# A change to a kernel

A Trainium2 kernel in raw Bass. Each change is traced through the code before it is run; then its result is given, and at the end why.

## The inputs

The reference program's inputs, by name, type and shape:

~~~text
x: float32 [32, 64, 256]
ctx_1024: float32 [32, 1601, 256]
L0_xattn_Wq: float32 [256, 256]
L0_xattn_Wk: float32 [256, 256]
L0_xattn_Wv: float32 [256, 256]
L0_attn_Wq: float32 [256, 64]
L0_attn_Wk: float32 [256, 64]
L0_attn_Wv: float32 [256, 256]
L0_ffn_w1: float32 [1024, 256]
L0_ffn_conv_w: float32 [1024, 1, 3]
L0_ffn_conv_b: float32 [1024]
L0_ffn_w2: float32 [256, 1024]
L1_xattn_W_kv: float32 [256, 512]
L1_xattn_W_q: float32 [256, 256]
L1_xattn_W_proj: float32 [256, 256]
L1_xattn_b_proj: float32 [256]
L1_attn_Wq: float32 [16, 16, 16]
L1_attn_Wk: float32 [16, 16, 16]
L1_attn_Wv: float32 [16, 16, 16]
L1_attn_W_O: float32 [256, 256]
L1_ffn_router_w: float32 [8, 256]
L1_ffn_gate_w: float32 [8, 1024, 256]
L1_ffn_up_w: float32 [8, 1024, 256]
L1_ffn_down_w: float32 [8, 256, 1024]
~~~

## The kernel

This version passes the check below. Parts that the changes do not touch are left out, as marked.

~~~python
from contextlib import ExitStack
import concourse.bass as bass
from concourse import mybir
ALU = mybir.AluOpType
ACT = mybir.ActivationFunctionType
F32 = mybir.dt.float32
F32R = mybir.dt.float32r
BF16 = mybir.dt.bfloat16
AX = mybir.AxisListType.X
P = 128
B, S, D = 32, 64, 256
NK = 1601
NKP = NK + 1
TILES = B * S // P
KT = D // P
KEY_TILES = -(-NK // P)
LAST_KEYS = NK - (KEY_TILES - 1) * P
HEADS, HD = 16, 16
PAIRS = HEADS // 2
HPT = P // HD
HID = 1024
HT = HID // P
EXPERTS = 8
CHUNK = 512
CHUNKS = B * S // CHUNK
TPC = CHUNK // P
BPC = CHUNK // S
EPS = 1e-5
MASKED = -1e30
MAGIC = 12582912.0
KEY_CHUNKS = [(c, min(512, NK - c)) for c in range(0, NK, 512)]
KEY_CHUNKS_EVEN = [(c, min(512, NKP - c)) for c in range(0, NKP, 512)]
MAX_UNITS = 2 * PAIRS
K_PIECES = [("k", o, c) for o in range(KT) for c in range(len(KEY_CHUNKS_EVEN))]
V_PIECES = [("v", t, min(t + 2, KEY_TILES)) for t in range(0, KEY_TILES, 2)]
PIECES = K_PIECES + V_PIECES
PIECE_AFTER = (0, 2, 4, 6, 8, 10, 12, 14, 15)
PROBS = 3
QUARTERS = 4
HPQ = HEADS // QUARTERS
WEIGHTS = dict(sq=64, sk=64, sv=D, ck=D, cv=D, cq=D, cp=D, hq=P, hk=P, hv=P, router=EXPERTS)
def keys_of(t):
    return P if t < KEY_TILES - 1 else LAST_KEYS
class Tally:
    def __init__(self, **per):
        self.base, self.done, self.trip, self.per = 0, 0, None, per
        self.rate = 0
    def up(self, n=1):
        self.done += n
        return self.now()
    def now(self, less=0):
        fixed = self.base + self.done - less
        return fixed if self.trip is None else self.trip * self.rate + fixed
    def enter(self, phase, trip, first=0):
        self.rate = self.per.get(phase, 0)
        self.base, self.done, self.trip = self.base + self.done - first * self.rate, 0, trip
    def leave(self, phase, trips, first=0):
        assert self.done == self.rate, (phase, self.done, self.rate)
        self.base, self.done, self.trip = self.base + (first + trips) * self.rate, 0, None
def build(nc, io, out):
    ctx = ExitStack()
    with ctx:
        def sb(name, shape, dt=F32):
            return ctx.enter_context(nc.sbuf_tensor(name, shape, dt))
        def sem(name):
            return ctx.enter_context(nc.semaphore(name))
# ... lines 67 to 76 left out
        ident = sb("ident", [P, P])
# ... lines 78 to 82 left out
        causal = sb("causal", [P, P])
        neghalf = sb("neghalf", [P, 1])
        eps = sb("eps", [P, 1])
        carrier_g = sb("carrier_g", [P, HT])
        carrier_v = sb("carrier_v", [P, 1])
        rank = sb("rank", [P, EXPERTS])
        xn = sb("xn", [P, D])
        xnT = sb("xnT", [P, KT, P])
        big = sb("big", [P, 4096])
        w = {n: sb("w_" + n, [P, KT, width]) for n, width in WEIGHTS.items()}
        fold = sb("fold", [P, KT, D])
        vout = sb("vout", [P, KT, D])
# ... lines 95 to 100 left out
        stat = sb("stat", [P, 6])
        mv = sb("mv", [P, 2])
        rstd = sb("rstd", [P, 2])
        small = sb("small", [P, 96])
        mpart = sb("mpart", [P, PAIRS, 2])
        m8 = sb("m8", [P, 40])
        sh8 = sb("sh8", [40, 2, P], BF16)
        attn_ch = sb("attn_ch", [P, KT, P])
        PS = ctx.enter_context(nc.psum_tensor("PS", [P, 8 * 512], F32))
        def bank(n, width=512, rows=slice(0, P), at=0):
            return PS[rows, 512 * n + at:512 * n + at + width]
        ctxTv = ctxT[:, :, :].rearrange("p b (k n) -> p b k n", k=KT)
        kTv = kT[:, :, :].rearrange("p b (k n) -> p b k n", k=KT)
        ctxNf = ctxN[:, :, :, :].rearrange("p b t n -> p (b t n)")
        probsA = big[:, 0:NK]
        probsAT = big[:, 1664:1664 + KEY_TILES * P].rearrange("p (t q) -> p t q", q=P)
        qkT = big[:, 3328:3584].rearrange("p (k t) -> p k t", k=KT)
        qk_s = kT[0:64, 0, 0:256]
        v_s = kT[:, 0, 256:512]
        s_s = kT[:, 0, 512:640]
        p_s = kT[:, 0, 640:768]
        pT_s = kT[:, 0, 768:896]
# ... lines 123 to 139 left out
        s4_nmax = [small[:, 44 + 4 * n:48 + 4 * n] for n in range(2)]
        s4_sum = [small[:, 52 + 4 * n:56 + 4 * n] for n in range(2)]
        s4_inv = [small[:, 60 + 4 * n:64 + 4 * n] for n in range(2)]
        cat = sb("cat", [P, D])
        gates = sb("gates", [P, TILES, EXPERTS])
        weighed_sb = sb("weighed", [P, D])
        xnTall = big[:, :].rearrange("p (k t) -> p k t", k=KT)
# ... lines 147 to 151 left out
        rsmall = qbd[:, 0, 0, :]
        S_ = {n: sem(n) for n in """
            weights_in consts_ready ctxT_in ctxN_in ctxB0_in ctxB1_in expert0_in expert1_in out_stored
            vec_step pool_step act_step ln_var ln_rstd xn_ready xn_ps xnT_ready
            fold_ps fold_ready tern_sum tern_ps
            qk_ps qk_ready scores_ps nmax_ready probsA_ready pT_ps pT_ready av_ps att_ready attT_ps attT_ready outA_ps x_done
            qkv_ps qkv_ready ss_ps snmax_ready sp_ready spT_ps spT_ready so_ps
# ... lines 159 to 167 left out
        NCONST = 22
# ... lines 169 to 177 left out
        WEIGHTS_IN = 16 * len(loads)
        XDONE_A = 2 * TILES
        XDONE_F = XDONE_A + TILES
        XDONE_B = XDONE_F + 3 * TILES
        XNT_READY_B = 4 * TILES
        @block.sync
        def _(sp):
            for dst, src in loads:
                sp.dma_start(dst, src).then_inc(s.weights_in, 16)
            def pair_of(src, i):
                return src[bass.ds(2 * i, 2), :, :].rearrange("b p n -> p b n")
            sp.dma_start(ctxT[:, :, :], pair_of(io["ctxT"], 0)).then_inc(s.ctxT_in, 16)
            sp.wait_ge(s.fold_ps, 2)
            nkeys = ctxN[:, :, :, :].rearrange("p b t n -> p b (t n)")
            sp.dma_start(nkeys, pair_of(io["ctxN"], 0)).then_inc(s.ctxN_in, 16)
            with sp.Fori(1, TILES) as i:
                sp.wait_ge(s.scores_ps, i)
                sp.dma_start(ctxT[:, :, :], pair_of(io["ctxT"], i)).then_inc(s.ctxT_in, 16)
                sp.wait_ge(s.av_ps, i)
                sp.dma_start(nkeys, pair_of(io["ctxN"], i)).then_inc(s.ctxN_in, 16)
            sp.wait_ge(s.scores_ps, TILES)
            for n in range(2):
                sp.dma_start(ctxT[:, n, :], io["ctxT"][n, :, :]).then_inc((s.ctxB0_in, s.ctxB1_in)[n], 16)
            with sp.Fori(1, TILES) as i:
                for n in range(2):
                    sp.wait_ge(s.proj_ps, i * (2 * len(PIECES)) + (n - 1) * len(PIECES))
                    sp.dma_start(ctxT[:, n, :], io["ctxT"][bass.ds(2 * i + n, 1), :, :].rearrange("b p n -> (b p) n"))\
                      .then_inc((s.ctxB0_in, s.ctxB1_in)[n], 16)
            sp.wait_ge(s.proj_ps, B * len(PIECES))
            sp.dma_start(expert_w[0], io["experts"][0, :, :]).then_inc(s.expert0_in, 16)
            sp.wait_ge(s.x_done, XDONE_B)
            sp.dma_start(expert_w[1], io["experts"][1, :, :]).then_inc(s.expert1_in, 16)
            with sp.Fori(1, EXPERTS // 2) as i:
                for n in range(2):
                    sp.wait_ge(s.eo_ps, i * (2 * CHUNKS * TPC) + (n - 1) * CHUNKS * TPC)
                    sp.dma_start(expert_w[n], io["experts"][bass.ds(2 * i + n, 1), :, :].rearrange("e p n -> (e p) n"))\
                      .then_inc((s.expert0_in, s.expert1_in)[n], 16)
            sp.wait_ge(s.eo_added, EXPERTS * CHUNKS * TPC)
            sp.dma_start(out, x[:, :, :]).then_inc(s.out_stored, 16)
            sp.wait_ge(s.out_stored, 16)
        @block.gpsimd
        def _(g):
# ... lines 220 to 241 left out
                            pattern=[[HD, HPT]], channel_multiplier=-1).then_inc(s.consts_ready, 1)
            g.wait_ge(s.consts_ready, 21)
            g.memset(causal[S:P, 0:S], MASKED).then_inc(s.consts_ready, 1)
            def rsqrt():
                g.wait_ge(s.ln_var, var.up())
                g.tensor_tensor(rstd[:, 0:1], mv[:, 1:2], eps[:, :], ALU.add).then_inc(s.pool_step, 1)
                g.wait_ge(s.pool_step, step.up())
                g.tensor_tensor(rstd[:, 1:2], rstd[:, 0:1], neghalf[:, :], ALU.pow).then_inc(s.ln_rstd, 1)
            def enter(phase, i, first=0):
                for t in (step, var):
                    t.enter(phase, i, first)
            def leave(phase, n, first=0):
                for t in (step, var):
                    t.leave(phase, n, first)
            with g.Fori(0, TILES) as i:
                enter("A", i)
                rsqrt()
                rsqrt()
            leave("A", TILES)
            hsc = Tally(F=HT)
            with g.Fori(0, CHUNKS) as c:
                enter("F", c)
# ... lines 264 to 281 left out
            def round_keys(n):
                g.wait_ge(s.proj_sb, psb.up(len(PIECES)))
                g.tensor_tensor(carrier_g[:, 0:1], eps[:, :], eps[:, :], ALU.add)
                g.tensor_copy(kTr[:, :, :], kTv[:, n, :, :]).then_inc(s.kTr_ready, 1)
            def spread_queries(b):
                for to, done in ((qbdr, s.qbdr_ready), (qbd, s.qbd_ready)):
                    g.tensor_tensor(to[:, b, :, :].rearrange("p a (h q) -> p a h q", h=HPT),
                                    qT[:, :, None, b * S:b * S + S].broadcast_to([P, KT, HPT, S]),
                                    head_of[:, None, :, None].broadcast_to([P, KT, HPT, S]), ALU.mult).then_inc(done, 1)
            def finish():
                rsqrt()
                g.wait_ge(s.sqkv_ready, sqk.up(3))
                for q in range(QUARTERS):
                    a, h = divmod(q * HPQ, HPT)
                    if q >= 2:
                        g.wait_ge(s.s4_ps, s4p.up())
                    g.tensor_tensor(skbd[q % 2], skT[:, a, None, :].broadcast_to([P, HPQ, P]),
                                    head_of[:, h:h + HPQ, None].broadcast_to([P, HPQ, P]), ALU.mult).then_inc(s.skbd_ready, 1)
                s4p.up(2)
# ... lines 301 to 332 left out
            with g.Fori(0, TILES) as i:
                enter("M", i)
                xt.enter("M", i)
                rsqrt()
                g.wait_ge(s.xnT_ready, XNT_READY_B + xt.up())
                g.tensor_copy(xnTall[:, :, bass.ds(i * P, P)], xnT[:, :, :]).then_inc(s.xT_all, 1)
        @block.scalar
        def _(act):
            names = dict(xn_ps=dict(A=2, B=2, M=1), qk_ps=dict(A=1), nmax=dict(A=1), attT=dict(A=1), qkv=dict(A=1),
                         snmax=dict(A=1), spT=dict(A=1),
                         xqT=dict(F=TPC), rows=dict(F=2), conv=dict(F=HT),
                         proj=dict(B=2 * len(PIECES)), sc=dict(B=2 * KEY_TILES), pv=dict(B=2 * KEY_TILES),
                         qB=dict(B=1), sqkv=dict(B=1), s4=dict(B=QUARTERS), p4T=dict(B=QUARTERS), qbd=dict(B=2))
            T = {k: Tally(**v) for k, v in names.items()}
            def enter(phase, i, first=0):
                for t in T.values():
                    t.enter(phase, i, first)
            def leave(phase, n, first=0):
                for t in T.values():
                    t.leave(phase, n, first)
            def copy_xnT(at=0):
                act.wait_ge(s.xn_ps, T["xn_ps"].up())
                act.copy(xnT[:, :, :].rearrange("p k t -> p (k t)"), bank(at, 256)).then_inc(s.xnT_ready, 1)
            act.wait_ge(s.consts_ready, NCONST)
            act.copy(identb[:, :], ident[:, :]).then_inc(s.consts_ready, 1)
            act.wait_ge(s.fold_ps, 1)
            act.copy(fold[:, :, :].rearrange("p k n -> p (k n)"), bank(0)).then_inc(s.fold_ready, 1)
            act.wait_ge(s.fold_ps, 2)
            act.copy(vout[:, :, :].rearrange("p k n -> p (k n)"), bank(1)).then_inc(s.fold_ready, 1)
            with act.Fori(0, TILES) as i:
                enter("A", i)
                copy_xnT()
                act.wait_ge(s.qk_ps, T["qk_ps"].up())
                act.copy(qkT.rearrange("p k t -> p (k t)"), bank(1, 256)).then_inc(s.qk_ready, 1)
                act.wait_ge(s.nmax_ready, T["nmax"].up())
                act.activation(probsA, PS[:, 2048:2048 + NK], ACT.Exp, bias=small[:, 1:2], scale=1 / 16,
                               accum_out=small[:, 2:3]).then_inc(s.probsA_ready, 1)
                act.wait_ge(s.attT_ps, T["attT"].up())
                act.copy(xnT[:, :, :].rearrange("p k t -> p (k t)"), bank(0, 256)).then_inc(s.attT_ready, 1)
                copy_xnT()
                act.wait_ge(s.qkv_ps, T["qkv"].up())
                act.copy(qk_s, bank(1, 256, slice(0, 64))).then_inc(s.qkv_ready, 1)
                act.copy(v_s, bank(2, 256)).then_inc(s.qkv_ready, 1)
                act.wait_ge(s.snmax_ready, T["snmax"].up())
                act.activation(p_s, s_s, ACT.Exp, bias=small[:, 5:6], scale=1 / 8,
                               accum_out=small[:, 6:7]).then_inc(s.sp_ready, 1)
                act.wait_ge(s.spT_ps, T["spT"].up())
                act.copy(pT_s, bank(4, P)).then_inc(s.spT_ready, 1)
            leave("A", TILES)
            with act.Fori(0, CHUNKS) as c:
                enter("F", c)
                for k in range(TPC):
# ... lines 385 to 408 left out
            def finish(g):
                if g == 2:
                    copy_xnT(7)
                if g == 3:
                    act.wait_ge(s.sqkv_ps, T["sqkv"].up())
                    act.copy(sqT.rearrange("p k t -> p (k t)"), bank(7, 256)).then_inc(s.sqkv_ready, 1)
                    act.copy(skT.rearrange("p k t -> p (k t)"), bank(7, 256, at=256)).then_inc(s.sqkv_ready, 1)
                    act.copy(v4, bank(6, 256)).then_inc(s.sqkv_ready, 1)
                if g in (5, 7, 9, 11):
                    n = (g - 5) // 2 % 2
                    act.wait_ge(s.s4_masked, T["s4"].up())
                    for k in range(HPQ):
                        act.activation(s4[n][:, k, :], s4[n][:, k, :], ACT.Exp, bias=s4_nmax[n][:, k:k + 1], scale=HD ** -0.5,
                                       accum_out=s4_sum[n][:, k:k + 1]).then_inc(s.p4_ready, 1)
                if g in (6, 8, 10, 12):
                    act.wait_ge(s.p4T_ps, T["p4T"].up())
                    act.copy(p4T.rearrange("p h t -> p (h t)"), bank(7)).then_inc(s.p4T_ready, 1)
            def prepare(g):
                if g == 19:
                    copy_xnT(7)
                if g == 20:
                    act.wait_ge(s.qB_ps, T["qB"].up())
                    act.mul(qT.rearrange("p k t -> p (k t)"), bank(7, 256), HD ** -0.5).then_inc(s.qB_ready, 1)
# ... lines 432 to 478 left out
                    act.activation(silu_g[n % 2], bank(n % 2), ACT.Silu).then_inc(s.silu_g_ready, 1)
        @block.tensor
        def _(pe):
            names = dict(xn=dict(A=2, B=2, M=1), xnT=dict(A=2, B=2, M=1), qk=dict(A=1), probsA=dict(A=1), pT=dict(A=4),
                         att=dict(A=1), attT=dict(A=1), qkv=dict(A=2), sp=dict(A=1), spT=dict(A=1),
                         xq=dict(F=TPC), xqT=dict(F=TPC), diag=dict(F=2), h_scaled=dict(F=HT), hmax=dict(F=1), hq=dict(F=HT),
                         psb=dict(B=2 * len(PIECES)), mx=dict(B=2 * MAX_UNITS), m8=dict(B=2), shift=dict(B=4),
# ... lines 486 to 489 left out
            T = {k: Tally(**v) for k, v in names.items()}
            def enter(phase, i, first=0):
                for t in T.values():
                    t.enter(phase, i, first)
            def leave(phase, n, first=0):
                for t in T.values():
                    t.leave(phase, n, first)
# ... lines 497 to 508 left out
            pe.wait_ge(s.fold_ready, 2)
            def transpose_xn(to=0):
                pe.wait_ge(s.xn_ready, T["xn"].up())
                for k in range(KT):
                    mm = pe.transpose(bank(to, P, at=k * P), xn[:, k * P:k * P + P], ident[:, :])
                mm.then_inc(s.xn_ps, 1)
            with pe.Fori(0, TILES) as i:
                enter("A", i)
                transpose_xn()
                pe.wait_ge(s.xnT_ready, T["xnT"].up())
                for o in range(KT):
                    for k in range(KT):
                        mm = pe.matmul(bank(1, P, at=o * P), fold[:, k, o * P:o * P + P], xnT[:, k, :], start=k == 0, stop=k == KT - 1)
                mm.then_inc(s.qk_ps, 1)
                pe.wait_ge(s.qk_ready, T["qk"].up())
                pe.wait_ge(s.ctxT_in, T["ctx"].up(16))
                for n, (c, width) in enumerate(KEY_CHUNKS):
                    for k in range(KT):
                        for b in range(2):
                            mm = pe.matmul(bank(4 + n, width, slice(b * S, b * S + S)), qkT[:, k, b * S:b * S + S],
                                           ctxTv[:, b, k, c:c + width], start=k == 0, stop=k == KT - 1)
                mm.then_inc(s.scores_ps, 1)
                pe.wait_ge(s.probsA_ready, T["probsA"].up())
                for t in range(KEY_TILES):
                    mm = pe.transpose(bank(t // 4, P, slice(0, keys_of(t)), (t % 4) * P), probsA[:, t * P:t * P + keys_of(t)], ident[:, :])
                    if t % 4 == 3 or t == KEY_TILES - 1:
                        mm.then_inc(s.pT_ps, 1)
                pe.wait_ge(s.ctxN_in, T["ctx"].now())
                for t in range(KEY_TILES):
                    if t % 4 == 0:
                        pe.wait_ge(s.pT_ready, T["pT"].up())
                    rows = slice(0, keys_of(t))
                    for b in range(2):
                        mm = pe.matmul(bank(4, D, slice(b * S, b * S + S)), probsAT[rows, t, b * S:b * S + S], ctxN[rows, b, t, :],
                                       start=t == 0, stop=t == KEY_TILES - 1)
                mm.then_inc(s.av_ps, 1)
                pe.wait_ge(s.att_ready, T["att"].up())
                for k in range(KT):
                    mm = pe.transpose(bank(0, P, at=k * P), xn[:, k * P:k * P + P], ident[:, :])
                mm.then_inc(s.attT_ps, 1)
                pe.wait_ge(s.attT_ready, T["attT"].up())
                for k in range(KT):
                    mm = pe.matmul(bank(1, D), xnT[:, k, :], vout[:, k, :], start=k == 0, stop=k == KT - 1)
                mm.then_inc(s.outA_ps, 1)
                transpose_xn()
                pe.wait_ge(s.xnT_ready, T["xnT"].up())
                for n, m in enumerate(("sq", "sk")):
                    for k in range(KT):
                        pe.matmul(bank(1, P, slice(0, 64), n * P), w[m][:, k, :], xnT[:, k, :], start=k == 0, stop=k == KT - 1)
                for k in range(KT):
                    mm = pe.matmul(bank(2, D), xnT[:, k, :], w["sv"][:, k, :], start=k == 0, stop=k == KT - 1)
                mm.then_inc(s.qkv_ps, 1)
                pe.wait_ge(s.qkv_ready, T["qkv"].up(2))
                pe.matmul(bank(3, P), qk_s[:, 0:P], qk_s[:, P:2 * P], start=True, stop=True).then_inc(s.ss_ps, 1)
                pe.wait_ge(s.sp_ready, T["sp"].up())
                pe.transpose(bank(4, P), p_s, ident[:, :]).then_inc(s.spT_ps, 1)
                pe.wait_ge(s.spT_ready, T["spT"].up())
                pe.matmul(bank(5, D), pT_s, v_s, start=True, stop=True).then_inc(s.so_ps, 1)
                T["x_done"].up(2)
            leave("A", TILES)
            with pe.Fori(0, CHUNKS) as c:
                enter("F", c)
                for k in range(TPC):
# ... lines 572 to 635 left out
            def weigh(n, t):
                rows = slice(0, keys_of(t))
                pe.wait_ge(s.pr_ready, T["pr"].up())
                for g in range(KT):
                    for j in range(4):
                        mm = pe.matmul(bank(4, P, slice(32 * j, 32 * j + 32), g * P), ctxN[rows, n, t, g * P + 32 * j:g * P + 32 * j + 32],
                                       probs[rows, t % PROBS, (4 * g + j) * P:(4 * g + j) * P + P],
                                       start=t == 0 and g == 0, stop=t == KEY_TILES - 1, skip_group_check=True)
                mm.then_inc(s.pv_done, 1)
# ... lines 645 to 708 left out
            def prepare(g):
                if g == 19:
                    transpose_xn(7)
                if g == 20:
                    pe.wait_ge(s.xnT_ready, T["xnT"].up())
                    for o in range(KT):
                        for k in range(KT):
                            mm = pe.matmul(bank(7, P, at=o * P), w["cq"][:, k, o * P:o * P + P], xnT[:, k, :], start=k == 0, stop=k == KT - 1)
                    mm.then_inc(s.qB_ps, 1)
# ... lines 718 to 759 left out
            def pe_pair(first, last):
                for n in range(2):
                    pe_batch(n, first, last)
                T["ctxB"].up(16)
# ... lines 764 to 823 left out
        def _(v):
# ... lines 825 to 831 left out
            T = {k: Tally(**q) for k, q in names.items()}
            def enter(phase, i, first=0):
                for t in T.values():
                    t.enter(phase, i, first)
            def leave(phase, n, first=0):
                for t in T.values():
                    t.leave(phase, n, first)
            def own():
                return T["step"].up()
            def layer_norm(xi):
                moments(xi)
                return normalize(xi)
            def moments(xi):
                v.bn_stats(stat[:, :], xi).then_inc(s.vec_step, 1)
                v.wait_ge(s.vec_step, own())
                v.tensor_copy(carrier_v[:, :], eps[:, :])
                v.bn_aggr(mv[:, :], stat[:, :]).then_inc(s.ln_var, 1)
            def normalize(xi):
                v.wait_ge(s.ln_rstd, T["rstd"].up())
                return v.tensor_scalar(xn[:, :], xi, mv[:, 0:1], rstd[:, 1:2], ALU.subtract, ALU.mult)
            def diagonals(at):
                for k in range(TPC):
                    ins = v.tensor_scalar(diag[:, k, :], ident[:, :], small[:, at + k:at + k + 1], None, ALU.mult)
                    if k < TPC - 1:
                        ins.then_inc(s.vec_step, 1)
                T["step"].up(TPC - 1)
                ins.then_inc(s.diag_ready, 1)
            def side_taps(j):
                acc = hacc[j % 2].rearrange("p (b t) -> p b t", b=BPC)
                v.wait_ge(s.conv_mid, T["mid"].up())
                v.scalar_tensor_tensor(acc, hpad[j % 3][:, :, 0:S], convw[:, j, 0:1], acc, ALU.mult, ALU.add).then_inc(s.vec_step, 1)
                v.wait_ge(s.vec_step, own())
                v.scalar_tensor_tensor(acc, hpad[j % 3][:, :, 2:S + 2], convw[:, j, 2:3], acc, ALU.mult, ALU.add).then_inc(s.conv_done, 1)
# ... lines 865 to 878 left out
            for n, (r, q) in enumerate(((w1_raw, w1q), (w2_raw, w2q))):
# ... lines 880 to 882 left out
                v.wait_ge(s.vec_step, own())
                v.tensor_scalar(q[:, :, :].rearrange("p a n -> p (a n)"), r, -1.0, None, ALU.max).then_inc(s.vec_step, 1)
                v.wait_ge(s.vec_step, own())
            with v.Fori(0, TILES) as i:
                enter("A", i)
                xi = x[:, bass.ds(i, 1), :].rearrange("p a n -> p (a n)")
                layer_norm(xi).then_inc(s.xn_ready, 1)
                v.wait_ge(s.scores_ps, T["scores"].up())
                v.tensor_reduce(small[:, 0:1], PS[:, 2048:2048 + NK], AX, ALU.max).then_inc(s.vec_step, 1)
                v.wait_ge(s.vec_step, own())
                v.tensor_scalar(small[:, 1:2], small[:, 0:1], -1 / 16, None, ALU.mult).then_inc(s.nmax_ready, 1)
                for q in range(4):
                    v.wait_ge(s.pT_ps, T["pT"].up())
                    if q < 3:
                        v.tensor_copy(probsAT[:, 4 * q:4 * q + 4, :].rearrange("p t q -> p (t q)"), bank(q)).then_inc(s.pT_ready, 1)
                    else:
                        v.tensor_copy(probsAT[0:LAST_KEYS, 12, :], bank(3, P, slice(0, LAST_KEYS))).then_inc(s.pT_ready, 1)
                v.wait_ge(s.probsA_ready, T["probsA"].up())
                v.reciprocal(small[:, 3:4], small[:, 2:3]).then_inc(s.vec_step, 1)
                v.wait_ge(s.vec_step, own())
                v.wait_ge(s.av_ps, T["av"].up())
                v.tensor_scalar(xn[:, :], bank(4, D), small[:, 3:4], None, ALU.mult).then_inc(s.att_ready, 1)
                v.wait_ge(s.outA_ps, T["outA"].up())
                v.tensor_tensor(xi, bank(1, D), xi, ALU.add).then_inc(s.x_done, 1)
                v.wait_ge(s.x_done, T["x_done"].up())
                v.tensor_copy(carrier_v[:, :], eps[:, :])
                layer_norm(xi).then_inc(s.xn_ready, 1)
                v.wait_ge(s.ss_ps, T["ss"].up())
                v.tensor_tensor(s_s, bank(3, P), causal[:, :], ALU.add).then_inc(s.vec_step, 1)
                v.wait_ge(s.vec_step, own())
                v.tensor_reduce(small[:, 4:5], s_s, AX, ALU.max).then_inc(s.vec_step, 1)
                v.wait_ge(s.vec_step, own())
                v.tensor_scalar(small[:, 5:6], small[:, 4:5], -1 / 8, None, ALU.mult).then_inc(s.snmax_ready, 1)
                v.wait_ge(s.sp_ready, T["sp"].up())
                v.reciprocal(small[:, 7:8], small[:, 6:7]).then_inc(s.vec_step, 1)
                v.wait_ge(s.vec_step, own())
                v.wait_ge(s.so_ps, T["so"].up())
                v.scalar_tensor_tensor(xi, bank(5, D), small[:, 7:8], xi, ALU.mult, ALU.add).then_inc(s.x_done, 1)
                T["x_done"].up()
            leave("A", TILES)
            for n in range(3):
                v.memset(hpad[n], 0.0).then_inc(s.vec_step, 1)
            v.wait_ge(s.vec_step, T["step"].up(3))
# ... lines 926 to 1015 left out
            def finish(g, xi):
                if g == 0:
                    v.wait_ge(s.po_ps, T["po"].up())
                    v.tensor_tensor(xi, bank(7, D), xi, ALU.add).then_inc(s.vec_step, 1)
                    v.wait_ge(s.vec_step, own())
                    v.tensor_tensor(xi, xi, bias_p[:, :], ALU.add).then_inc(s.x_done, 1)
                    v.wait_ge(s.x_done, T["x_done"].up())
                    v.tensor_copy(carrier_v[:, :], eps[:, :])
                    moments(xi)
                if g == 1:
                    normalize(xi).then_inc(s.xn_ready, 1)
                if g in (4, 6, 8, 10):
                    q = (g - 4) // 2
                    if q >= 2:
                        v.wait_ge(s.p4T_ps, T["p4T"].up())
                    v.wait_ge(s.s4_ps, T["s4"].up())
                    v.tensor_tensor(s4[q % 2], bank(6).rearrange("p (h t) -> p h t", h=HPQ),
                                    causal[:, None, :].broadcast_to([P, HPQ, P]), ALU.add).then_inc(s.vec_step, 1)
                    v.wait_ge(s.vec_step, own())
                    v.tensor_reduce(s4_max, s4[q % 2], AX, ALU.max).then_inc(s.vec_step, 1)
                    v.wait_ge(s.vec_step, own())
                    v.tensor_scalar(s4_nmax[q % 2], s4_max, -(HD ** -0.5), None, ALU.mult).then_inc(s.s4_masked, 1)
                if g in (7, 9, 11, 13):
                    q = (g - 7) // 2
                    v.wait_ge(s.p4_ready, T["p4"].up(HPQ))
                    v.reciprocal(s4_inv[q % 2], s4_sum[q % 2]).then_inc(s.vec_step, 1)
                    v.wait_ge(s.vec_step, own())
                    v.wait_ge(s.o4_ps, T["o4"].up())
                    v.tensor_tensor(cat[:, q * HPQ * HD:(q + 1) * HPQ * HD].rearrange("p (h e) -> p h e", h=HPQ),
                                    bank(5, HPQ * HD).rearrange("p (h e) -> p h e", h=HPQ),
                                    s4_inv[q % 2][:, :, None].broadcast_to([P, HPQ, HD]), ALU.mult).then_inc(s.cat_ready, 1)
                if g == 15:
                    T["p4T"].up(2)
                    v.wait_ge(s.wo_ps, T["wo"].up())
                    for b in range(2):
                        rows = slice(b * S, b * S + S)
                        v.tensor_tensor(xi[rows, :], bank(5 + b, D, rows), xi[rows, :], ALU.add).then_inc(s.x_done, 1)
                    T["x_done"].up(2)
            def prepare(g, xi):
                if g == 17:
                    moments(xi)
                if g == 18:
                    normalize(xi).then_inc(s.xn_ready, 1)
            def vec_pair(before, after):
                for b in range(2):
                    maxima(b, before is None)
                    for t in range(KEY_TILES):
                        rows = slice(0, keys_of(t))
                        v.wait_ge(s.pr_ready, T["pr"].up())
                        if t == 0:
                            v.tensor_copy(probs_sum[:, :], probs[:, 0, :]).then_inc(s.sum_done, 1)
                        else:
                            v.wait_ge(s.sum_done, T["pr"].now(less=1))
                            v.tensor_tensor(probs_sum[rows, :], probs_sum[rows, :], probs[rows, t % PROBS, :], ALU.add).then_inc(s.sum_done, 1)
                        if before is not None:
                            finish(b * KEY_TILES + t, before)
                        if after is not None:
                            prepare(b * KEY_TILES + t, after)
            def tile_of_x(i):
                return x[:, bass.ds(i, 1), :].rearrange("p a n -> p (a n)")
            prepare(17, x[:, 0, :])
            prepare(18, x[:, 0, :])
            vec_pair(None, x[:, 1, :])
# ... lines 1079 to 1096 left out
            def rows16(at):
                return small[:, at:at + TILES]
            def wide(a):
                return a[:, :, None].broadcast_to([P, TILES, EXPERTS])
# ... lines 1101 to 1162 left out
def kernel(**inputs):
# ... lines 1164 to 1168 left out
    def rows(m):
        return np.ascontiguousarray(m.reshape(-1, P, m.shape[-1]).transpose(1, 0, 2))
    def by_head(m):
        out = np.zeros((P, KT, P), m.dtype)
        for h in range(HEADS):
            r = (h % HPT) * HD
            out[r:r + HD, h // HPT, r:r + HD] = m[h]
        return out
# ... lines 1177 to 1204 left out
    for name, m in arrays.items():
        fed[f"in_{name}"] = np.ascontiguousarray(m)
        io[name] = nc.dram_tensor(f"in_{name}", m.shape, mb.dt.from_np(m.dtype), kind="ExternalInput").ap()
    out = nc.dram_tensor("out", (P, TILES, D), F32, kind="ExternalOutput").ap()
# ... lines 1209 to 1212 left out
~~~

## The check

Each version is built for the chip and then run in the instruction-level simulator with its race detector on. The run must end, and the outputs must be finite and agree with the reference within bounds. A version can fail by a data race, a semaphore race, a deadlock, NaN or inf, wrong values, a read of memory that it has not written, or a refusal by the build. The simulator fills memory that was never written with NaN and refuses most reads of bytes that still belong to an earlier tile.

## Change 1, to the kernel above

~~~diff
--- before.py
+++ after.py
@@ -87,6 +87,7 @@
         carrier_v = sb("carrier_v", [P, 1])
         rank = sb("rank", [P, EXPERTS])
         xn = sb("xn", [P, D])
+        cat = sb("cat", [P, D])
         xnT = sb("xnT", [P, KT, P])
         big = sb("big", [P, 4096])
         w = {n: sb("w_" + n, [P, KT, width]) for n, width in WEIGHTS.items()}
@@ -101,6 +102,9 @@
         stat = sb("stat", [P, 6])
         mv = sb("mv", [P, 2])
         rstd = sb("rstd", [P, 2])
+        stat_s = sb("stat_s", [P, 6])
+        mv_s = sb("mv_s", [P, 2])
+        rstd_s = sb("rstd_s", [P, 2])
         small = sb("small", [P, 96])
         mpart = sb("mpart", [P, PAIRS, 2])
         m8 = sb("m8", [P, 40])
@@ -115,6 +119,10 @@
         probsA = big[:, 0:NK]
         probsAT = big[:, 1664:1664 + KEY_TILES * P].rearrange("p (t q) -> p t q", q=P)
         qkT = big[:, 3328:3584].rearrange("p (k t) -> p k t", k=KT)
+        att = cat[:, :]
+        attT = attn_ch
+        xs = big[:, 3584:3840]
+        xsT = big[:, 3840:4096].rearrange("p (k t) -> p k t", k=KT)
         qk_s = kT[0:64, 0, 0:256]
         v_s = kT[:, 0, 256:512]
         s_s = kT[:, 0, 512:640]
@@ -140,7 +148,6 @@
         s4_nmax = [small[:, 44 + 4 * n:48 + 4 * n] for n in range(2)]
         s4_sum = [small[:, 52 + 4 * n:56 + 4 * n] for n in range(2)]
         s4_inv = [small[:, 60 + 4 * n:64 + 4 * n] for n in range(2)]
-        cat = sb("cat", [P, D])
         gates = sb("gates", [P, TILES, EXPERTS])
         weighed_sb = sb("weighed", [P, D])
         xnTall = big[:, :].rearrange("p (k t) -> p k t", k=KT)
@@ -152,7 +159,7 @@
         rsmall = qbd[:, 0, 0, :]
         S_ = {n: sem(n) for n in """
             weights_in consts_ready ctxT_in ctxN_in ctxB0_in ctxB1_in expert0_in expert1_in out_stored
-            vec_step pool_step act_step ln_var ln_rstd xn_ready xn_ps xnT_ready
+            vec_step pool_step ln_var ln_rstd xn_ready xn_ps xnT_ready xs_ready xs_ps xsT_ready
             fold_ps fold_ready tern_sum tern_ps
             qk_ps qk_ready scores_ps nmax_ready probsA_ready pT_ps pT_ready av_ps att_ready attT_ps attT_ready outA_ps x_done
             qkv_ps qkv_ready ss_ps snmax_ready sp_ready spT_ps spT_ready so_ps
@@ -179,7 +186,7 @@
         XDONE_A = 2 * TILES
         XDONE_F = XDONE_A + TILES
         XDONE_B = XDONE_F + 3 * TILES
-        XNT_READY_B = 4 * TILES
+        XNT_READY_B = 3 * TILES
         @block.sync
         def _(sp):
             for dst, src in loads:
@@ -242,7 +249,7 @@
                             pattern=[[HD, HPT]], channel_multiplier=-1).then_inc(s.consts_ready, 1)
             g.wait_ge(s.consts_ready, 21)
             g.memset(causal[S:P, 0:S], MASKED).then_inc(s.consts_ready, 1)
-            def rsqrt():
+            def rsqrt(mv=mv, rstd=rstd):
                 g.wait_ge(s.ln_var, var.up())
                 g.tensor_tensor(rstd[:, 0:1], mv[:, 1:2], eps[:, :], ALU.add).then_inc(s.pool_step, 1)
                 g.wait_ge(s.pool_step, step.up())
@@ -253,11 +260,15 @@
             def leave(phase, n, first=0):
                 for t in (step, var):
                     t.leave(phase, n, first)
-            with g.Fori(0, TILES) as i:
-                enter("A", i)
+            rsqrt()
+            rsqrt()
+            with g.Fori(1, TILES - 1) as i:
+                enter("A", i, 1)
+                rsqrt(mv_s, rstd_s)
                 rsqrt()
-                rsqrt()
-            leave("A", TILES)
+            leave("A", TILES - 2, 1)
+            rsqrt(mv_s, rstd_s)
+            rsqrt(mv_s, rstd_s)
             hsc = Tally(F=HT)
             with g.Fori(0, CHUNKS) as c:
                 enter("F", c)
@@ -338,7 +349,7 @@
                 g.tensor_copy(xnTall[:, :, bass.ds(i * P, P)], xnT[:, :, :]).then_inc(s.xT_all, 1)
         @block.scalar
         def _(act):
-            names = dict(xn_ps=dict(A=2, B=2, M=1), qk_ps=dict(A=1), nmax=dict(A=1), attT=dict(A=1), qkv=dict(A=1),
+            names = dict(xn_ps=dict(A=1, B=2, M=1), xs_ps=dict(A=1), qk_ps=dict(A=1), nmax=dict(A=1), attT=dict(A=1), qkv=dict(A=1),
                          snmax=dict(A=1), spT=dict(A=1),
                          xqT=dict(F=TPC), rows=dict(F=2), conv=dict(F=HT),
                          proj=dict(B=2 * len(PIECES)), sc=dict(B=2 * KEY_TILES), pv=dict(B=2 * KEY_TILES),
@@ -359,26 +370,52 @@
             act.copy(fold[:, :, :].rearrange("p k n -> p (k n)"), bank(0)).then_inc(s.fold_ready, 1)
             act.wait_ge(s.fold_ps, 2)
             act.copy(vout[:, :, :].rearrange("p k n -> p (k n)"), bank(1)).then_inc(s.fold_ready, 1)
-            with act.Fori(0, TILES) as i:
-                enter("A", i)
-                copy_xnT()
+            def copy_qkT():
                 act.wait_ge(s.qk_ps, T["qk_ps"].up())
-                act.copy(qkT.rearrange("p k t -> p (k t)"), bank(1, 256)).then_inc(s.qk_ready, 1)
+                act.copy(qkT.rearrange("p k t -> p (k t)"), bank(0, 256, at=256)).then_inc(s.qk_ready, 1)
+            def copy_xsT():
+                act.wait_ge(s.xs_ps, T["xs_ps"].up())
+                act.copy(xsT.rearrange("p k t -> p (k t)"), bank(1, 256)).then_inc(s.xsT_ready, 1)
+            def copy_qkv():
+                act.wait_ge(s.qkv_ps, T["qkv"].up())
+                act.copy(qk_s, bank(1, 256, slice(0, 64), 256)).then_inc(s.qkv_ready, 1)
+                act.copy(v_s, bank(2, 256)).then_inc(s.qkv_ready, 1)
+            def exp_s():
+                act.wait_ge(s.snmax_ready, T["snmax"].up())
+                act.activation(p_s, s_s, ACT.Exp, bias=small[:, 5:6], scale=1 / 8,
+                               accum_out=small[:, 6:7]).then_inc(s.sp_ready, 1)
+            def copy_pT_s():
+                act.wait_ge(s.spT_ps, T["spT"].up())
+                act.copy(pT_s, bank(1, P)).then_inc(s.spT_ready, 1)
+            def act_pair_a(first, last):
+                if not first:
+                    copy_xsT()
                 act.wait_ge(s.nmax_ready, T["nmax"].up())
                 act.activation(probsA, PS[:, 2048:2048 + NK], ACT.Exp, bias=small[:, 1:2], scale=1 / 16,
                                accum_out=small[:, 2:3]).then_inc(s.probsA_ready, 1)
+                if not first:
+                    copy_qkv()
+                    exp_s()
+                if not last:
+                    copy_xnT()
+                if not first:
+                    copy_pT_s()
+                if not last:
+                    copy_qkT()
                 act.wait_ge(s.attT_ps, T["attT"].up())
-                act.copy(xnT[:, :, :].rearrange("p k t -> p (k t)"), bank(0, 256)).then_inc(s.attT_ready, 1)
-                copy_xnT()
-                act.wait_ge(s.qkv_ps, T["qkv"].up())
-                act.copy(qk_s, bank(1, 256, slice(0, 64))).then_inc(s.qkv_ready, 1)
-                act.copy(v_s, bank(2, 256)).then_inc(s.qkv_ready, 1)
-                act.wait_ge(s.snmax_ready, T["snmax"].up())
-                act.activation(p_s, s_s, ACT.Exp, bias=small[:, 5:6], scale=1 / 8,
-                               accum_out=small[:, 6:7]).then_inc(s.sp_ready, 1)
-                act.wait_ge(s.spT_ps, T["spT"].up())
-                act.copy(pT_s, bank(4, P)).then_inc(s.spT_ready, 1)
-            leave("A", TILES)
+                act.copy(attT[:, :, :].rearrange("p k t -> p (k t)"), bank(5, 256)).then_inc(s.attT_ready, 1)
+            copy_xnT()
+            copy_qkT()
+            act_pair_a(True, False)
+            with act.Fori(1, TILES - 1) as i:
+                enter("A", i, 1)
+                act_pair_a(False, False)
+            leave("A", TILES - 2, 1)
+            act_pair_a(False, True)
+            copy_xsT()
+            copy_qkv()
+            exp_s()
+            copy_pT_s()
             with act.Fori(0, CHUNKS) as c:
                 enter("F", c)
                 for k in range(TPC):
@@ -479,7 +516,7 @@
                     act.activation(silu_g[n % 2], bank(n % 2), ACT.Silu).then_inc(s.silu_g_ready, 1)
         @block.tensor
         def _(pe):
-            names = dict(xn=dict(A=2, B=2, M=1), xnT=dict(A=2, B=2, M=1), qk=dict(A=1), probsA=dict(A=1), pT=dict(A=4),
+            names = dict(xn=dict(A=1, B=2, M=1), xnT=dict(A=1, B=2, M=1), xs=dict(A=1), xsT=dict(A=1), qk=dict(A=1), probsA=dict(A=1), pT=dict(A=4),
                          att=dict(A=1), attT=dict(A=1), qkv=dict(A=2), sp=dict(A=1), spT=dict(A=1),
                          xq=dict(F=TPC), xqT=dict(F=TPC), diag=dict(F=2), h_scaled=dict(F=HT), hmax=dict(F=1), hq=dict(F=HT),
                          psb=dict(B=2 * len(PIECES)), mx=dict(B=2 * MAX_UNITS), m8=dict(B=2), shift=dict(B=4),
@@ -512,14 +549,36 @@
                 for k in range(KT):
                     mm = pe.transpose(bank(to, P, at=k * P), xn[:, k * P:k * P + P], ident[:, :])
                 mm.then_inc(s.xn_ps, 1)
-            with pe.Fori(0, TILES) as i:
-                enter("A", i)
-                transpose_xn()
+            def queries_a():
                 pe.wait_ge(s.xnT_ready, T["xnT"].up())
                 for o in range(KT):
                     for k in range(KT):
-                        mm = pe.matmul(bank(1, P, at=o * P), fold[:, k, o * P:o * P + P], xnT[:, k, :], start=k == 0, stop=k == KT - 1)
+                        mm = pe.matmul(bank(0, P, at=256 + o * P), fold[:, k, o * P:o * P + P], xnT[:, k, :], start=k == 0, stop=k == KT - 1)
                 mm.then_inc(s.qk_ps, 1)
+            def transpose_xs():
+                pe.wait_ge(s.xs_ready, T["xs"].up())
+                for k in range(KT):
+                    mm = pe.transpose(bank(1, P, at=k * P), xs[:, k * P:k * P + P], ident[:, :])
+                mm.then_inc(s.xs_ps, 1)
+            def project_s():
+                pe.wait_ge(s.xsT_ready, T["xsT"].up())
+                for n, m in enumerate(("sq", "sk")):
+                    for k in range(KT):
+                        pe.matmul(bank(1, P, slice(0, 64), 256 + n * P), w[m][:, k, :], xsT[:, k, :], start=k == 0, stop=k == KT - 1)
+                for k in range(KT):
+                    mm = pe.matmul(bank(2, D), xsT[:, k, :], w["sv"][:, k, :], start=k == 0, stop=k == KT - 1)
+                mm.then_inc(s.qkv_ps, 1)
+            def scores_s():
+                pe.wait_ge(s.qkv_ready, T["qkv"].up(2))
+                pe.matmul(bank(3, P), qk_s[:, 0:P], qk_s[:, P:2 * P], start=True, stop=True).then_inc(s.ss_ps, 1)
+            def transpose_p_s():
+                pe.wait_ge(s.sp_ready, T["sp"].up())
+                pe.transpose(bank(1, P), p_s, ident[:, :]).then_inc(s.spT_ps, 1)
+            def weigh_s():
+                pe.wait_ge(s.spT_ready, T["spT"].up())
+                pe.matmul(bank(2, D, at=256), pT_s, v_s, start=True, stop=True).then_inc(s.so_ps, 1)
+                T["x_done"].up()
+            def pe_pair_a(first, last):
                 pe.wait_ge(s.qk_ready, T["qk"].up())
                 pe.wait_ge(s.ctxT_in, T["ctx"].up(16))
                 for n, (c, width) in enumerate(KEY_CHUNKS):
@@ -528,11 +587,17 @@
                             mm = pe.matmul(bank(4 + n, width, slice(b * S, b * S + S)), qkT[:, k, b * S:b * S + S],
                                            ctxTv[:, b, k, c:c + width], start=k == 0, stop=k == KT - 1)
                 mm.then_inc(s.scores_ps, 1)
+                if not first:
+                    transpose_xs()
+                    project_s()
                 pe.wait_ge(s.probsA_ready, T["probsA"].up())
                 for t in range(KEY_TILES):
-                    mm = pe.transpose(bank(t // 4, P, slice(0, keys_of(t)), (t % 4) * P), probsA[:, t * P:t * P + keys_of(t)], ident[:, :])
+                    to = (5, 6, 7, 0)[t // 4]
+                    mm = pe.transpose(bank(to, P, slice(0, keys_of(t)), (t % 4) * P), probsA[:, t * P:t * P + keys_of(t)], ident[:, :])
                     if t % 4 == 3 or t == KEY_TILES - 1:
                         mm.then_inc(s.pT_ps, 1)
+                if not first:
+                    scores_s()
                 pe.wait_ge(s.ctxN_in, T["ctx"].now())
                 for t in range(KEY_TILES):
                     if t % 4 == 0:
@@ -542,30 +607,36 @@
                         mm = pe.matmul(bank(4, D, slice(b * S, b * S + S)), probsAT[rows, t, b * S:b * S + S], ctxN[rows, b, t, :],
                                        start=t == 0, stop=t == KEY_TILES - 1)
                 mm.then_inc(s.av_ps, 1)
+                if not last:
+                    transpose_xn()
+                if not first:
+                    transpose_p_s()
+                if not last:
+                    queries_a()
                 pe.wait_ge(s.att_ready, T["att"].up())
                 for k in range(KT):
-                    mm = pe.transpose(bank(0, P, at=k * P), xn[:, k * P:k * P + P], ident[:, :])
+                    mm = pe.transpose(bank(5, P, at=k * P), att[:, k * P:k * P + P], ident[:, :])
                 mm.then_inc(s.attT_ps, 1)
+                if not first:
+                    weigh_s()
                 pe.wait_ge(s.attT_ready, T["attT"].up())
                 for k in range(KT):
-                    mm = pe.matmul(bank(1, D), xnT[:, k, :], vout[:, k, :], start=k == 0, stop=k == KT - 1)
+                    mm = pe.matmul(bank(3, D, at=256), attT[:, k, :], vout[:, k, :], start=k == 0, stop=k == KT - 1)
                 mm.then_inc(s.outA_ps, 1)
-                transpose_xn()
-                pe.wait_ge(s.xnT_ready, T["xnT"].up())
-                for n, m in enumerate(("sq", "sk")):
-                    for k in range(KT):
-                        pe.matmul(bank(1, P, slice(0, 64), n * P), w[m][:, k, :], xnT[:, k, :], start=k == 0, stop=k == KT - 1)
-                for k in range(KT):
-                    mm = pe.matmul(bank(2, D), xnT[:, k, :], w["sv"][:, k, :], start=k == 0, stop=k == KT - 1)
-                mm.then_inc(s.qkv_ps, 1)
-                pe.wait_ge(s.qkv_ready, T["qkv"].up(2))
-                pe.matmul(bank(3, P), qk_s[:, 0:P], qk_s[:, P:2 * P], start=True, stop=True).then_inc(s.ss_ps, 1)
-                pe.wait_ge(s.sp_ready, T["sp"].up())
-                pe.transpose(bank(4, P), p_s, ident[:, :]).then_inc(s.spT_ps, 1)
-                pe.wait_ge(s.spT_ready, T["spT"].up())
-                pe.matmul(bank(5, D), pT_s, v_s, start=True, stop=True).then_inc(s.so_ps, 1)
-                T["x_done"].up(2)
-            leave("A", TILES)
+                T["x_done"].up()
+            transpose_xn()
+            queries_a()
+            pe_pair_a(True, False)
+            with pe.Fori(1, TILES - 1) as i:
+                enter("A", i, 1)
+                pe_pair_a(False, False)
+            leave("A", TILES - 2, 1)
+            pe_pair_a(False, True)
+            transpose_xs()
+            project_s()
+            scores_s()
+            transpose_p_s()
+            weigh_s()
             with pe.Fori(0, CHUNKS) as c:
                 enter("F", c)
                 for k in range(TPC):
@@ -841,12 +912,12 @@
             def layer_norm(xi):
                 moments(xi)
                 return normalize(xi)
-            def moments(xi):
+            def moments(xi, stat=stat, mv=mv):
                 v.bn_stats(stat[:, :], xi).then_inc(s.vec_step, 1)
                 v.wait_ge(s.vec_step, own())
                 v.tensor_copy(carrier_v[:, :], eps[:, :])
                 v.bn_aggr(mv[:, :], stat[:, :]).then_inc(s.ln_var, 1)
-            def normalize(xi):
+            def normalize(xi, xn=xn, mv=mv, rstd=rstd):
                 v.wait_ge(s.ln_rstd, T["rstd"].up())
                 return v.tensor_scalar(xn[:, :], xi, mv[:, 0:1], rstd[:, 1:2], ALU.subtract, ALU.mult)
             def diagonals(at):
@@ -883,43 +954,65 @@
                 v.wait_ge(s.vec_step, own())
                 v.tensor_scalar(q[:, :, :].rearrange("p a n -> p (a n)"), r, -1.0, None, ALU.max).then_inc(s.vec_step, 1)
                 v.wait_ge(s.vec_step, own())
-            with v.Fori(0, TILES) as i:
-                enter("A", i)
-                xi = x[:, bass.ds(i, 1), :].rearrange("p a n -> p (a n)")
-                layer_norm(xi).then_inc(s.xn_ready, 1)
+            def tile_of_x(i):
+                return x[:, bass.ds(i, 1), :].rearrange("p a n -> p (a n)")
+            def norm_s(xi):
+                v.wait_ge(s.x_done, T["x_done"].now())
+                v.tensor_copy(carrier_v[:, :], eps[:, :])
+                moments(xi, stat_s, mv_s)
+                normalize(xi, xs, mv_s, rstd_s).then_inc(s.xs_ready, 1)
+            def mask_s():
+                v.wait_ge(s.ss_ps, T["ss"].up())
+                v.tensor_tensor(s_s, bank(3, P), causal[:, :], ALU.add).then_inc(s.vec_step, 1)
+                v.wait_ge(s.vec_step, own())
+                v.tensor_reduce(small[:, 4:5], s_s, AX, ALU.max).then_inc(s.vec_step, 1)
+                v.wait_ge(s.vec_step, own())
+                v.tensor_scalar(small[:, 5:6], small[:, 4:5], -1 / 8, None, ALU.mult).then_inc(s.snmax_ready, 1)
+            def add_s(xi):
+                v.wait_ge(s.sp_ready, T["sp"].up())
+                v.reciprocal(small[:, 7:8], small[:, 6:7]).then_inc(s.vec_step, 1)
+                v.wait_ge(s.vec_step, own())
+                v.wait_ge(s.so_ps, T["so"].up())
+                v.scalar_tensor_tensor(xi, bank(2, D, at=256), small[:, 7:8], xi, ALU.mult, ALU.add).then_inc(s.x_done, 1)
+                T["x_done"].up()
+            def vec_pair_a(before, xi, after):
+                if before is not None:
+                    norm_s(before)
                 v.wait_ge(s.scores_ps, T["scores"].up())
                 v.tensor_reduce(small[:, 0:1], PS[:, 2048:2048 + NK], AX, ALU.max).then_inc(s.vec_step, 1)
                 v.wait_ge(s.vec_step, own())
                 v.tensor_scalar(small[:, 1:2], small[:, 0:1], -1 / 16, None, ALU.mult).then_inc(s.nmax_ready, 1)
+                if after is not None:
+                    layer_norm(after).then_inc(s.xn_ready, 1)
                 for q in range(4):
                     v.wait_ge(s.pT_ps, T["pT"].up())
                     if q < 3:
-                        v.tensor_copy(probsAT[:, 4 * q:4 * q + 4, :].rearrange("p t q -> p (t q)"), bank(q)).then_inc(s.pT_ready, 1)
+                        v.tensor_copy(probsAT[:, 4 * q:4 * q + 4, :].rearrange("p t q -> p (t q)"), bank(5 + q)).then_inc(s.pT_ready, 1)
                     else:
-                        v.tensor_copy(probsAT[0:LAST_KEYS, 12, :], bank(3, P, slice(0, LAST_KEYS))).then_inc(s.pT_ready, 1)
+                        v.tensor_copy(probsAT[0:LAST_KEYS, 12, :], bank(0, P, slice(0, LAST_KEYS))).then_inc(s.pT_ready, 1)
+                if before is not None:
+                    mask_s()
                 v.wait_ge(s.probsA_ready, T["probsA"].up())
                 v.reciprocal(small[:, 3:4], small[:, 2:3]).then_inc(s.vec_step, 1)
                 v.wait_ge(s.vec_step, own())
                 v.wait_ge(s.av_ps, T["av"].up())
-                v.tensor_scalar(xn[:, :], bank(4, D), small[:, 3:4], None, ALU.mult).then_inc(s.att_ready, 1)
+                v.tensor_scalar(att, bank(4, D), small[:, 3:4], None, ALU.mult).then_inc(s.att_ready, 1)
+                if before is not None:
+                    add_s(before)
                 v.wait_ge(s.outA_ps, T["outA"].up())
-                v.tensor_tensor(xi, bank(1, D), xi, ALU.add).then_inc(s.x_done, 1)
-                v.wait_ge(s.x_done, T["x_done"].up())
-                v.tensor_copy(carrier_v[:, :], eps[:, :])
-                layer_norm(xi).then_inc(s.xn_ready, 1)
-                v.wait_ge(s.ss_ps, T["ss"].up())
-                v.tensor_tensor(s_s, bank(3, P), causal[:, :], ALU.add).then_inc(s.vec_step, 1)
-                v.wait_ge(s.vec_step, own())
-                v.tensor_reduce(small[:, 4:5], s_s, AX, ALU.max).then_inc(s.vec_step, 1)
-                v.wait_ge(s.vec_step, own())
-                v.tensor_scalar(small[:, 5:6], small[:, 4:5], -1 / 8, None, ALU.mult).then_inc(s.snmax_ready, 1)
-                v.wait_ge(s.sp_ready, T["sp"].up())
-                v.reciprocal(small[:, 7:8], small[:, 6:7]).then_inc(s.vec_step, 1)
-                v.wait_ge(s.vec_step, own())
-                v.wait_ge(s.so_ps, T["so"].up())
-                v.scalar_tensor_tensor(xi, bank(5, D), small[:, 7:8], xi, ALU.mult, ALU.add).then_inc(s.x_done, 1)
+                v.tensor_tensor(xi, bank(3, D, at=256), xi, ALU.add).then_inc(s.x_done, 1)
                 T["x_done"].up()
-            leave("A", TILES)
+            layer_norm(x[:, 0, :]).then_inc(s.xn_ready, 1)
+            vec_pair_a(None, x[:, 0, :], x[:, 1, :])
+            with v.Fori(1, TILES - 1) as i:
+                enter("A", i, 1)
+                vec_pair_a(tile_of_x(i - 1), tile_of_x(i), tile_of_x(i + 1))
+            leave("A", TILES - 2, 1)
+            vec_pair_a(x[:, TILES - 2, :], x[:, TILES - 1, :], None)
+            norm_s(x[:, TILES - 1, :])
+            mask_s()
+            add_s(x[:, TILES - 1, :])
+            v.wait_ge(s.x_done, XDONE_A)
             for n in range(3):
                 v.memset(hpad[n], 0.0).then_inc(s.vec_step, 1)
             v.wait_ge(s.vec_step, T["step"].up(3))
@@ -1071,8 +1164,6 @@
                             finish(b * KEY_TILES + t, before)
                         if after is not None:
                             prepare(b * KEY_TILES + t, after)
-            def tile_of_x(i):
-                return x[:, bass.ds(i, 1), :].rearrange("p a n -> p (a n)")
             prepare(17, x[:, 0, :])
             prepare(18, x[:, 0, :])
             vec_pair(None, x[:, 1, :])
~~~

### Trace

1. Hunks in order.
- SBUF: `cat` is allocated earlier; `stat_s`, `mv_s`, `rstd_s` are added. `att = cat[:, :]`, `attT = attn_ch`, `xs` is big 3584:3840, `xsT` is big 3840:4096.
- Semaphores: `act_step` goes; `xs_ready`, `xs_ps`, `xsT_ready` come. `XNT_READY_B` becomes 3*TILES.
- GpSimd: `rsqrt` gains arguments; phase A is peeled to 2 calls, a loop of 14 trips, 2 calls.
- ScalarE: phase A is split into helpers; `act_pair_a(first, last)`; xn_ps A=1, xs_ps A=1.
- TensorE: `pe_pair_a`; query product in bank 0 at 256; xs transpose and q/k in bank 1; v and self output in bank 2; self scores and outA in bank 3; probability transposes in 5, 6, 7, 0; attT in bank 5.
- VectorE: `norm_s`, `mask_s`, `add_s`, `vec_pair_a`; a wait for XDONE_A before the `hpad` memset; `tile_of_x` moves up.

2. Tally arithmetic. TILES = 2048/128 = 16; `Fori(1, TILES - 1)` runs i = 1..14. PE `xn`: prologue 1, first pair 1, so `enter("A", i, 1)` gives base 2-1 = 1; at i=1 the wait is 1+1+1 = 3, the third `xn_ready`. `leave` gives base 1+15 = 16, and the last pair takes none. Vector produces 1+1+14 = 16. For `xs`: base -1, i=1 waits 1, i=7 waits 7, i=14 waits 14, then 15 and 16. Both agree.

3. Vector counts. A former trip used `own()` seven times: two norms, reduce, reciprocal, two in the mask, reciprocal. The new loop trip uses norm_s 1, reduce 1, layer_norm 1, mask 2, two reciprocals: 7. Prologue with first pair 4, last pair 6, epilogue 4: 14+98 = 112 = 16*7. The `done == rate` assertion holds; the names table is partly left out but these rates follow from the former body. `rstd`: 2, 2 per trip, 1, 1 = 32.

4. x_done. The first pair adds 1; base = 1-2 = -1; `T["x_done"].now()` at i=1 is 2-1 = 1, the outA add of tile 0. At i=7 it is 13 = 1+6*2. After the loop base is 29, so the last pair waits 29, adds two, the epilogue waits 31 and reaches 32 = XDONE_A. PE counts 1, 28, 2, 1 = 32. All increments come from Vector, so no other increment can satisfy these waits.

5. XNT_READY_B. `copy_xnT` runs 1+1+14 = 16 times in A and 2 per tile in B, 32. The sum is 48 = 3*16, so the M wait of GpSimd is right.

6. Do the GpSimd calls pair with the right statistics? Vector order: x0 (mv), x1 (mv); per trip `norm_s` (mv_s) then `layer_norm(after)` (mv); last, two `norm_s`. GpSimd has the same order. Before `mv` is rewritten, Vector has waited `ln_rstd`, which follows the GpSimd read. Before `rstd` is rewritten, GpSimd waits `ln_var`, issued after the Vector normalize with semaphore waits between. The pair of consecutive `mv_s` calls at the end is separated the same way. Ordered.

7. Deadlock, trip i=1. PE: `qk_ready` (copied by ACT in the first pair) gives scores. Vector: `norm_s` needs x_done 1, then scores, then `nmax_ready`. ACT: `copy_xsT` needs `xs_ps`, which PE issues after scores; then Exp. PE `project_s`, then probability transposes after `probsA_ready`. ACT `copy_qkv` needs `qkv_ps`, already issued. Vector copies four pT pieces; PE `scores_s` needs `qkv_ready`, available; `mask_s` follows; ACT `exp_s` follows. PE `av`, `transpose_xn`; ACT `copy_xnT`; PE `transpose_p_s` needs `sp_ready`, already done; ACT `copy_pT_s`; PE `queries_a`; ACT `copy_qkT`. Vector's att comes before `add_s`, so PE attT can run, then `weigh_s`, which lets `add_s` run. ACT attT, PE outA, Vector add. No cycle. First pair and last pair merely omit matched pieces on each engine; the epilogue chain xs, qkv, ss, exp, pT, so matches on all four.

8. Scores banks 4 to 7. New scores overwrite bank 4 (av, read by Vector): PE waited `att_ready`. Bank 5 held attT: `attT_ready` was waited before outA. Banks 6 and 7: four `pT_ready` waits at t=0, 4, 8, 12. The Exp and max both read 2048:3649; `probsA_ready` follows both through `nmax_ready`. Closed.

9. Bank 0 carries three things: xn transpose 0:256, query product 256:512, last probability piece 0:128. Can PE write one while another is read? The piece is written after `qk_ready` was waited at the pair's head. `transpose_xn` comes after the fourth `pT_ready`. `queries_a` waits `xnT_ready`. The Trainium skill makes any simultaneous access of one bank and quadrant by two engines an error even at disjoint columns, and these waits separate even those.

10. Banks 1, 2, 3 likewise. Bank 1: xs transpose, then q/k after `xsT_ready`, then p transpose after `sp_ready`, itself after PE waited `qkv_ready` twice; the next xs transpose comes after `spT_ready`. Bank 2: v copied before `qkv_ready`; the self output at 256 is read in `add_s`; the next v product comes after `xs_ready`, which Vector issues after that `add_s`. Bank 3: outA of tile i-1 at 256 is read by the add, x_done is waited, then `xs_ready`, then PE's self scores; outA of tile i is written after `att_ready`, which Vector issues after `mask_s` read 0:128. All ordered.

11. `first_mm` clears the bits of a whole bank over the written quadrants, as the Trainium skill states. Does any group stay open when another starts in its bank? Each q, k, v, query and output group finishes its k=0,1 before the next start. Score and av groups split partitions 0-63 and 64-127, different quadrants. No partial sum is lost.

12. SBUF reuse. probsAT ends at 1664+13*128 = 3328, qkT at 3584, xs at 3840, xsT at 4096: disjoint. `xn` of tile i+1 is written after `scores_ps`(i), past the earlier transpose. `xsT` is rewritten after `xs_ps`, later on PE than the last `project_s`. `attT` and `att` are guarded by `attT_ps` and `outA_ps`. `qkT`(i+1) is written after `qk_ps`, which follows the scores reading qkT(i). `p_s`, `pT_s`, `v_s` and small 4:8 are guarded by `snmax_ready`, `spT_ps`, `qkv_ps`, `sp_ready`. Each new name is written before its first read.

13. Operand checks: `bank(1, 256, slice(0, 64), 256)` reads what `bank(1, P, slice(0, 64), 256 + n * P)` writes. `bank(3, D, at=256)` and `bank(2, D, at=256)` end at 512, inside one bank. Vector ops take at most one PSUM tensor. GpSimd touches only SBUF.

14. Does `bn_stats` now directly follow a wait? The prologue `layer_norm(x[:, 0, :])` comes straight after `v.wait_ge(s.vec_step, own())`, where the code elsewhere inserts `carrier_v`. Previously a loop head stood there. The Trainium skill does not say that this instruction cannot follow a wait; the data it reads is x, not the quantized weight. This remains a build question without printed evidence of refusal.

15. `act_step` vanishes; whether left-out lines use it cannot be seen. Phase F entry on PE is also left out; Vector's `hpad` memset follows the new XDONE_A wait, after `so_ps` of tile 15, hence after all PE work of A.

16. Weighing: counts, banks and cycles all close. The riskiest new access is PE's self scores into bank 3 beside Vector's outA read; `pe.wait_ge(s.xs_ready, T["xs"].up())`, after Vector's x_done wait, closes it. What remains is the carrier question of step 14 and unseen uses of `act_step`. The forecast is a pass.

Verdict before the run: it passes the check (chance of passing: 79 in 100).

### Result

The version passed the check.

## Why change 1 passed

A near version failed with a data race:

~~~text
PsumBankConflict: PSUM bank conflict (core 0): Activation READ(PS) and the earlier PE WRITE(PS) both use PSUM bank 0, partitions 0-31, and nothing orders them: the earlier instruction is PE instruction #78 and engine Activation is only synchronized with PE instructions through #76.
Prior Instruction I-1687 :  PE Matmult out=[dt.float32@PS_set+128:[[4096, 128], [1, 128]]] in=[dt.float32@ident_set:[[128, 128], [1, 128]], dt.float32@cat_set+128:[[256, 128], [1, 128]]] start_tensor_calc=True stop_tensor_calc=True is_transpose=True tile_size=(128, 128) tile_position=(0, 0)  update:S[attT_ps]++1
[cut]
~~~

From that version to this one:

~~~diff
--- before.py
+++ after.py
@@ -404,5 +404,5 @@
                     copy_qkT()
                 act.wait_ge(s.attT_ps, T["attT"].up())
-                act.copy(attT[:, :, :].rearrange("p k t -> p (k t)"), bank(0, 256)).then_inc(s.attT_ready, 1)
+                act.copy(attT[:, :, :].rearrange("p k t -> p (k t)"), bank(5, 256)).then_inc(s.attT_ready, 1)
             copy_xnT()
             copy_qkT()
@@ -616,13 +616,11 @@
                 pe.wait_ge(s.att_ready, T["att"].up())
                 for k in range(KT):
-                    mm = pe.transpose(bank(0, P, at=k * P), att[:, k * P:k * P + P], ident[:, :])
+                    mm = pe.transpose(bank(5, P, at=k * P), att[:, k * P:k * P + P], ident[:, :])
                 mm.then_inc(s.attT_ps, 1)
                 if not first:
                     weigh_s()
                 pe.wait_ge(s.attT_ready, T["attT"].up())
-                if not last:
-                    pe.wait_ge(s.qk_ready, T["qk"].now() + 1)
                 for k in range(KT):
-                    mm = pe.matmul(bank(0, D, at=256), attT[:, k, :], vout[:, k, :], start=k == 0, stop=k == KT - 1)
+                    mm = pe.matmul(bank(3, D, at=256), attT[:, k, :], vout[:, k, :], start=k == 0, stop=k == KT - 1)
                 mm.then_inc(s.outA_ps, 1)
                 T["x_done"].up()
@@ -1003,5 +1001,5 @@
                     add_s(before)
                 v.wait_ge(s.outA_ps, T["outA"].up())
-                v.tensor_tensor(xi, bank(0, D, at=256), xi, ALU.add).then_inc(s.x_done, 1)
+                v.tensor_tensor(xi, bank(3, D, at=256), xi, ALU.add).then_inc(s.x_done, 1)
                 T["x_done"].up()
             layer_norm(x[:, 0, :]).then_inc(s.xn_ready, 1)
~~~

The easiest place to break is bank 0 at the end of a pair. `queries_a()` writes the query product there, and ACT reads it with `act.copy(qkT..., bank(0, 256, at=256))`. On PE the next instructions are the attT transposes. They wait only for `att_ready`, and Vector issues that without waiting for ACT's copy.

The near version sent those transposes to `bank(0, P, at=k * P)`. The message names such a transpose, reading `cat` and updating `attT_ps`, as PE #78, with ACT synchronized only through #76. The ACT reader is not named; it is likely `copy_qkT`, since its `qk_ps` comes from the last matmul before the two transposes. The near version's `qk_ready` wait stood after the transposes, so it could guard only outA. The columns are disjoint, but the message and the Trainium skill both count bank and 32-partition quadrant.

This version uses `bank(5, P, at=k * P)`. Bank 5's earlier Vector reader is closed by the four `pT_ready` waits before av, and its next PE writer by `attT_ready`. Bank 0 is next written after the next pair's `pe.wait_ge(s.qk_ready, T["qk"].up())`. outA, now in bank 3, is ordered by `att_ready` after `mask_s`, and by the `x_done` to `xs_ready` chain before the next self scores. The chip was not run.

The trace in hindsight. The forecast was right. Steps 8 to 10 decided it: step 9 lists bank 0's users and the waits between them, and step 10 closes bank 3. Step 8 closes bank 5 after attT, and gives the `pT_ready` waits for banks 6 and 7 without saying that they also guard the attT write into bank 5.

Step 10 is false in "PE waited `qkv_ready` twice": a trip has one wait, `T["qkv"].up(2)`, for two increments; the order still holds.

The other counts hold on recount: 4+98+6+4 = 112 steps, 32 for `x_done`, 48 for `XNT_READY_B`. Step 14's carrier doubt and step 15's `act_step` doubt rested on unseen builder behaviour and left-out lines; the pass settles both for the build and this simulator.

To carry over. When overlapping stages share PSUM banks, check for each PE write into a bank that the wait covering another engine's read of that bank and quadrant stands before that write, even when the columns are disjoint.
